# Layer-0 front end: a third rotation buffer for the transposed features, relocated scratch, and denser filler matmuls during the adjacency load

A Trainium2 kernel in raw Bass, reviewed for correctness before it was run.

## The reference

~~~python
import numpy as np
import jax
import jax.numpy as jnp
def _softmax(x, axis=-1):
    return jax.nn.softmax(x, axis=axis)
def _gelu(x):
    return jax.nn.gelu(x, approximate=True)
def _silu(x):
    return jax.nn.silu(x)
def _sigmoid(x):
    return jax.nn.sigmoid(x)
def _layernorm(x, axis=-1, eps=1e-05):
    m = jnp.mean(x, axis=axis, keepdims=True)
    v = jnp.var(x, axis=axis, keepdims=True)
    return (x - m) / jnp.sqrt(v + eps)
def _scatter_add(tgt, idx, src, axis=0):
    return tgt.at[idx].add(src)
def _segment_sum(src, seg, n):
    return jax.ops.segment_sum(src, seg, n)
kernel_name = 'mk_adj_preln_d4_adj_r2_de0d44'
def setup_inputs(seed: int=0):
    np.random.seed(seed)
    _w = jnp.asarray
    def _rec_inputs():
        import jax
        import jax.numpy as jnp
        _gk = jax.random.key(seed)
        x = -0.0002928 + 1 * jax.random.normal(jax.random.fold_in(_gk, 1), (2048, 256), jnp.float32)
        _w = (1.0 + jnp.arange(2048, dtype=jnp.float32)) ** (-0.5)
        _w = _w / _w.mean()
        _pij = jnp.clip(0.000976562 * _w[:, None] * _w[None, :], 0.0, 1.0)
        _a = jax.random.uniform(jax.random.fold_in(_gk, 2), (2048, 2048)) < _pij
        _a = jnp.logical_or(_a, jnp.eye(2048, dtype=bool))
        _af = _a.astype(jnp.float32)
        _af = _af * jax.random.uniform(jax.random.fold_in(_gk, 3), (2048, 2048), jnp.float32, 0.05, 1)
        adj = _af
        return (x, adj)
    x, adj = _rec_inputs()
    def _L0_gnn_setup():
        import jax, jax.numpy as jnp
        import numpy as np
        IN_F = 256
        OUT_F = 256
        N = 4096
        key = jax.random.key(seed)
        k1, k2, k3 = jax.random.split(key, 3)
        x = jax.random.normal(k1, (N, IN_F), dtype=jnp.float32)
        graph = jax.random.uniform(k2, (N, N), dtype=jnp.float32)
        std = float(np.sqrt(2.0 / (IN_F + OUT_F)))
        weight = jax.random.normal(k3, (IN_F, OUT_F), dtype=jnp.float32) * std
        bias = jnp.zeros((OUT_F,), dtype=jnp.float32)
        return {'x': x, 'graph': graph, 'weight': weight, 'bias': bias}
    _L0_gnn_all = _L0_gnn_setup()
    _L0_gnn_in = {k: v for k, v in _L0_gnn_all.items() if k in ('weight', 'bias')}
    del _L0_gnn_all
    def _L1_gnn_setup():
        import jax, jax.numpy as jnp
        import numpy as np
        N = 4096
        D = 256
        EPS = 1e-12
        key = jax.random.key(seed)
        k1, k2 = jax.random.split(key)
        cur = jax.random.normal(k1, (N, D), dtype=jnp.float32)
        incidence_m = jax.random.normal(k2, (N, N), dtype=jnp.float32)
        return {'cur': cur, 'incidence_m': incidence_m}
    _L1_gnn_all = _L1_gnn_setup()
    _L1_gnn_in = {k: v for k, v in _L1_gnn_all.items() if k in ()}
    del _L1_gnn_all
    def _L2_gnn_setup():
        import jax, jax.numpy as jnp
        import numpy as np
        N_HEADS = 4
        N_HIDDEN = 256
        SLOPE = 0.01
        NEG = -1000000000.0
        key = jax.random.key(seed)
        k1, k2, k3, k4 = jax.random.split(key, 4)
        N, F_IN = (4096, 256)
        h = jax.random.normal(k1, (N, F_IN), dtype=jnp.float32)
        W = jax.random.normal(k2, (F_IN, N_HIDDEN * N_HEADS), dtype=jnp.float32) * 0.05
        a = jax.random.normal(k3, (N_HEADS, 2 * N_HIDDEN, 1), dtype=jnp.float32) * 0.05
        adj_mat = jnp.where(jax.random.uniform(k4, (N, N)) < 0.01, 0.0, NEG).astype(jnp.float32)
        return {'h': h, 'adj_mat': adj_mat, 'W': W, 'a': a}
    _L2_gnn_all = _L2_gnn_setup()
    _L2_gnn_in = {k: v for k, v in _L2_gnn_all.items() if k in ('W', 'a')}
    del _L2_gnn_all
    def _L3_gnn_setup():
        import jax, jax.numpy as jnp
        import numpy as np
        def _bin_sign(v):
            return jnp.sign(v)
        def _bin_sign_z(v):
            return jnp.maximum(jnp.sign(v), 0.0)
        key = jax.random.key(seed)
        k1, k2, k3 = jax.random.split(key, 3)
        N, D_IN, D_OUT = (4096, 256, 256)
        x = jax.random.normal(k1, (N, D_IN), dtype=jnp.float32)
        support = jax.random.uniform(k2, (N, N), dtype=jnp.float32)
        weight = jax.random.normal(k3, (D_OUT, D_IN), dtype=jnp.float32)
        return {'x': x, 'support': support, 'weight': weight}
    _L3_gnn_all = _L3_gnn_setup()
    _L3_gnn_in = {k: v for k, v in _L3_gnn_all.items() if k in ('weight',)}
    del _L3_gnn_all
    return {'x': x, 'adj': adj, 'L0_gnn_weight': _L0_gnn_in['weight'], 'L0_gnn_bias': _L0_gnn_in['bias'], 'L2_gnn_W': _L2_gnn_in['W'], 'L2_gnn_a': _L2_gnn_in['a'], 'L3_gnn_weight': _L3_gnn_in['weight']}
def reference(x, adj, L0_gnn_weight, L0_gnn_bias, L2_gnn_W, L2_gnn_a, L3_gnn_weight):
    import jax
    import jax.numpy as jnp
    def _L0_gnn_ref(x, graph, weight, bias):
        import jax, jax.numpy as jnp
        import numpy as np
        IN_F = 256
        OUT_F = 256
        N = 4096
        gt = graph.T
        deg = jnp.sum(gt, axis=1)
        d_inv_sqrt = deg ** (-0.5)
        norm = d_inv_sqrt[:, None] * gt * d_inv_sqrt[None, :]
        h = x @ weight
        y = norm @ h + bias
        return y
    def _L1_gnn_ref(cur, incidence_m):
        import jax, jax.numpy as jnp
        import numpy as np
        N = 4096
        D = 256
        EPS = 1e-12
        mask = incidence_m > 0
        head = jax.lax.stop_gradient(mask.astype(incidence_m.dtype))
        head = head / jnp.maximum(jnp.sqrt(jnp.sum(head * head, axis=-1, keepdims=True)), EPS)
        inc = incidence_m + head
        edge_fea = inc @ cur
        edge_degree = jnp.sum(inc, axis=-1, keepdims=True)
        return edge_fea / edge_degree
    def _L2_gnn_ref(h, adj_mat, W, a):
        import jax, jax.numpy as jnp
        import numpy as np
        N_HEADS = 4
        N_HIDDEN = 256
        SLOPE = 0.01
        NEG = -1000000000.0
        N = h.shape[0]
        ht = (h @ W).reshape(N, N_HEADS, N_HIDDEN).transpose(1, 0, 2)
        a_src = a[:, :N_HIDDEN, 0]
        a_dst = a[:, N_HIDDEN:, 0]
        src = jnp.einsum('hnd,hd->hn', ht, a_src)
        dst = jnp.einsum('hnd,hd->hn', ht, a_dst)
        e = jax.nn.leaky_relu(src[:, :, None] + dst[:, None, :], SLOPE) + adj_mat[None]
        att = jax.nn.softmax(e, axis=-1)
        h_prime = jnp.einsum('hij,hjd->hid', att, ht)
        return h_prime.mean(axis=0)
    def _L3_gnn_ref(x, support, weight):
        import jax, jax.numpy as jnp
        import numpy as np
        def _bin_sign(v):
            return jnp.sign(v)
        def _bin_sign_z(v):
            return jnp.maximum(jnp.sign(v), 0.0)
        bw = _bin_sign(weight)
        ba = _bin_sign_z(x)
        xw = ba @ bw.T
        out = support @ xw
        return jax.nn.relu(out)
    h = jnp.maximum(_layernorm(x, axis=-1), 0.0)
    x = x + _L0_gnn_ref(h, adj, L0_gnn_weight, L0_gnn_bias)
    h = jnp.maximum(_layernorm(x, axis=-1), 0.0)
    x = x + _L1_gnn_ref(h, adj)
    h = jnp.maximum(_layernorm(x, axis=-1), 0.0)
    x = x + _L2_gnn_ref(h, adj, L2_gnn_W, L2_gnn_a)
    h = jnp.maximum(_layernorm(x, axis=-1), 0.0)
    x = x + _L3_gnn_ref(h, adj, L3_gnn_weight)
    return x
_drawn_inputs = setup_inputs
def setup_inputs(seed=0):
    import zlib
    import numpy as np
    out = dict(_drawn_inputs(seed))
    spreads = {'L0_gnn_bias': (0.0, 0.1)}
    factors = {}
    for name, (base, spread) in spreads.items():
        noise = np.random.default_rng([zlib.crc32(name.encode()), seed]).standard_normal(out[name].shape)
        drawn = base * np.exp(spread * noise) if base else spread * noise
        out[name] = jnp.asarray(drawn.astype(out[name].dtype))
    for name, factor in factors.items():
        out[name] = (out[name] * factor).astype(out[name].dtype)
    return out
~~~

## The kernel before

This version passed the check below.

Parts that the change does not touch are left out, as marked.

~~~python
from contextlib import ExitStack
import concourse.bass as bass
from concourse import mybir
F32 = mybir.dt.float32
F16 = mybir.dt.float16
ALU = mybir.AluOpType
ACT = mybir.ActivationFunctionType
AX_X = mybir.AxisListType.X
RMAX = bass.bass_isa.ReduceOp.max
P = 128
KB = 1024
ADJ_SCALE = 256.0
H_SCALE = 16.0
W_SCALE = 16.0
P_SCALE = 4096.0
LN_EPS = 1e-5
NORM_EPS = 1e-12
SLOPE = 0.01
def gnn_stack(nc, x_d, adj_d, w0_d, b0_d, w2_d, a2_d, w3_d, out_d):
    N, D = x_d.shape
    NB = N // P
    DC = D // P
    HEADS = a2_d.shape[0]
    HD = HEADS * D
    DE = D + 1
    DS = D + 2
    QB = 4
    NQ = NB // QB
    HALF = N // 2
    HBK = NB // 2
    TG = 4
    SLOTS = 6
    HALVES = 2 * NB
    XP = NB // 4
# ... lines 35 to 37 left out
    at_dram = nc.dram_tensor("adj_t_parts", (NB, P, 2 * N), F16, kind="Internal").ap()
    e_dram = nc.dram_tensor("exp_adj_t", (NB, NB, P, P), F32, kind="Internal").ap()
    u_dram = nc.dram_tensor("u_rows", (NB, HEADS, P), F32, kind="Internal").ap()
    with ExitStack() as ctx:
        def sb(name, shape, dt):
            return ctx.enter_context(nc.sbuf_tensor(name, shape, dt))
        def sem(name):
            return ctx.enter_context(nc.semaphore(name))
        x = sb("x", [P, NB, D], F32)
        ident = sb("ident", [P, P], F32)
        ident16 = sb("ident16", [P, P], F16)
        ones16 = sb("ones16", [P, P], F16)
        row_pair = sb("row_pair", [P, 2, D], F32)
        bias = row_pair[:, 0, :]
# ... lines 52 to 73 left out
        up_i = sb("up_i", [P, NB, HEADS], F32)
        neg_mean = sb("neg_mean", [P, QB], F32)
        inv_l = sb("inv_l", [P, 2, QB], F32)
        ARENA = 184 * KB + 512
        arena = sb("arena", [P, ARENA // 4], F32)
        def view(off, shape, dt):
            size = 4 if dt == F32 else 2
            n = 1
            for s in shape:
                n *= s
            words = (n * size + 3) // 4
            v = arena[:, off // 4:off // 4 + words]
            if dt == F16:
                v = v.bitcast(F16)
            if len(shape) == 1:
                return v
            names = " ".join("abcd"[:len(shape)])
            return v.rearrange(f"p ({names}) -> p {names}", **{"abcd"[k]: s for k, s in enumerate(shape)})
        nat = view(0, [NB, 2, NB, P], F16)
        G0 = 128 * KB
        g_hi = view(G0, [NB, D], F16)
        g_lo = view(G0 + 8 * KB, [NB, D], F16)
        w0_f = view(G0, [DC, D], F32)
        w0_hi = view(G0 + 2 * KB, [DC, D], F16)
        w0_lo = view(G0 + 3 * KB, [DC, D], F16)
        w3_f = view(G0 + 4 * KB, [DC, D], F32)
        w3_s = view(G0 + 6 * KB, [DC, D], F16)
        hrelu = view(G0 + 8 * KB, [2, D], F32)
        h0_t = view(G0 + 10 * KB, [2, 2 * DC, P], F16)
        H1 = 144 * KB
        hw = view(H1, [NB, D], F32)
        h1_hi = view(H1, [NB, DS], F16)
        h1_lo = view(H1 + NB * DS * 2, [NB, D], F16)
        STG = 162 * KB
        stage = view(STG, [4, HALF], F32)
        slots = [view(STG + 4 * KB * k, [HALF], F32) for k in range(5)] + [view(G0 + 12 * KB, [HALF], F32)]
        LN = 178 * KB
        ln_relu = view(LN, [2, D], F32)
        nat_max = view(LN + 2 * KB, [N], F16)
        HT = HEADS * NB * DS * 2
        H2T = 2 * HT + 48 * KB
        at = view(0, [2, 2, NB, P], F16)
        mask = view(16 * KB, [2, NB, P], F16)
        e_out = view(24 * KB, [2, NB, P], F32)
        w2_f = view(56 * KB, [DC, HD], F32)
        a_bc = view(64 * KB, [HEADS * 2 * D], F32)
        wa_junk = view(LN + 2 * KB, [D], F32)
        h2_hi = view(74 * KB, [2, D], F16)
        h2_lo = view(75 * KB, [2, D], F16)
        h2_t = view(H2T, [2 * DC, N], F16)
        w2_hi = view(H2T + 16 * KB, [DC, HD], F16)
        w2_lo = view(H2T + 20 * KB, [DC, HD], F16)
        ht_hi = view(0, [HEADS, NB, DS], F16)
        ht_lo = view(HT, [HEADS, NB, DS], F16)
        PR = 2 * HT
        prob = view(PR, [4, QB * P], F32)
        p_hi = view(PR + 8 * KB, [4, QB * P], F16)
        p_lo = view(PR + 12 * KB, [4, QB * P], F16)
        U = PR + 16 * KB
        u_bc = view(U, [HEADS, N], F32)
        RING3 = U + 32 * KB
        at3 = view(RING3, [4, 2, NB, P], F16)
        ba_loop = view(RING3 + 24 * KB, [QB, D], F16)
        bat_loop = view(RING3 + 26 * KB, [2, 2 * DC, P], F16)
        ba_tail = view(RING3 + 40 * KB, [QB, D], F16)
        bat_tail = view(RING3 + 42 * KB, [2, 2 * DC, P], F16)
        head_out = view(RING3 + 28 * KB, [QB, D], F32)
        xw = view(RING3 + 32 * KB, [NB, D], F16)
        up_t = view(RING3 + 32 * KB, [P], F32)
        e_in = view(RING3 + 40 * KB, [NB, QB * P], F32)
        EARLY = 4
        DINV_PIECES = ((0, 1), (1, 4), (4, 9), (9, NB))
        def row_slot(t):
            return 2 + (4 * t) // 3
        ps = ctx.enter_context(nc.psum_tensor("ps", [P, 8, 512], F32))
        def ps16(bank):
            return ps[:, bank, :].bitcast(F16)
        x_in = [sem(f"x_in{p}") for p in range(4)]
        w0_in = sem("w0_in")
        w3_in = sem("w3_in")
        w2_in = sem("w2_in")
        consts = sem("consts")
        ident_zero = sem("ident_zero")
        slot_in = [sem(f"slot_in{k}") for k in range(SLOTS)]
        half_in = [sem(f"half_in{k}") for k in range(4)]
        nat_hi_done = sem("nat_hi_done")
        nat_lo_done = sem("nat_lo_done")
        deg_done = sem("deg_done")
        max_made = sem("max_made")
        ht_ones = sem("ht_ones")
        sum4 = sem("sum4")
        dv = sem("dv")
        stats_done = sem("stats_done")
        rstd_done = sem("rstd_done")
        w3_signed = sem("w3_signed")
        w3_t_ps = sem("w3_t_ps")
        w3_t_done = sem("w3_t_done")
        w0_hi_done = sem("w0_hi_done")
        w0_lo_done = sem("w0_lo_done")
        relu0 = sem("relu0")
        h0_hi_done = sem("h0_hi_done")
        h0_lo_done = sem("h0_lo_done")
        h0_t_ps = sem("h0_t_ps")
        hw_ps = sem("hw_ps")
        hw_done = sem("hw_done")
        shift_done = sem("shift_done")
# ... lines 180 to 253 left out
        def _(sp):
# ... lines 255 to 270 left out
            def load_pass2(i, b, first):
                for s in range(2):
                    k = 2 * b + s
                    if first:
                        sp.wait_ge(nat_lo_done, HALVES)
                    else:
                        sp.wait_ge(t_ps, 2 * (4 * (i - 1) + k) + 2)
# ... lines 278 to 340 left out
        def _(pool):
            nc.gpsimd.memset(ident[:, :], 0.0).then_inc(ident_zero, 1)
            nc.gpsimd.memset(ones16[:, :], 1.0).then_inc(consts, 1)
            nc.gpsimd.memset(neg_half[:, :], -0.5).then_inc(consts, 1)
            pool.wait_ge(ident_zero, 1)
# ... lines 346 to 375 left out
            pool.wait_ge(dmax_part, 1)
            nc.gpsimd.partition_all_reduce(dmax[:, 1, :], dmax[:, 0, :], P, RMAX).then_inc(dmax_all, 1)
            for group in range(NQ * HEADS - 1):
                q = group // HEADS
                pool.wait_ge(head_scaled, (group + 1) * QB)
                nc.gpsimd.dma_start(x[:, QB * q:QB * (q + 1), :], head_out[:, :, :], accum_op=ALU.add
                                    ).then_inc(head_added, 16)
        @block.tensor
        def _(pe):
            mm = nc.tensor.matmul
            pe.wait_ge(consts, 4)
            def turn_w3():
                pe.wait_ge(w3_signed, 1)
                for c in range(DC):
                    for oc in range(DC):
                        ins = nc.tensor.transpose(ps16(5)[:, (c * DC + oc) * P:(c * DC + oc + 1) * P],
                                                  w3_s[:, oc, c * P:(c + 1) * P], ident16[:, :])
                ins.then_inc(w3_t_ps, 1)
            def degrees(n):
                j, s = n // 2, n % 2
                pe.wait_ge(nat_lo_done, n + 1)
                for a in range(s * HBK, (s + 1) * HBK):
                    for part in range(2):
                        ins = mm(ps[:, 4, a:a + 1], nat[:, a, part, j, :], ones16[:, 0:1], start=False,
                                 stop=(j == NB - 1 and part == 1), skip_group_check=True)
                return ins
            def h0_transposes(t):
                b = t % 2
                pe.wait_ge(relu0, t + 1)
                if t >= 2:
                    pe.wait_ge(h0_lo_done, t - 1)
                for c in range(DC):
                    ins = nc.tensor.transpose(ps[:, b, c * P:(c + 1) * P], hrelu[:, b, c * P:(c + 1) * P],
                                              ident[:, :])
                ins.then_inc(h0_t_ps, 1)
            def h0_products(t):
                b = t % 2
                pe.wait_ge(h0_lo_done, t + 1)
                if t == 0:
                    pe.wait_ge(w0_lo_done, 1)
                if t >= 2:
                    pe.wait_ge(hw_done, t - 1)
                n = 0
                for ha, wb in ((0, w0_hi), (0, w0_lo), (1, w0_hi)):
                    for c in range(DC):
                        ins = mm(ps[:, 2 + b, 0:D], h0_t[:, b, ha * DC + c, :], wb[:, c, :],
                                 start=(n == 0), stop=(n == 5))
                        n += 1
                ins.then_inc(hw_ps, 1)
            mm(ps[:, 4, 0:NB], ones16[:, :], zero16[:, :], start=True, stop=False, skip_group_check=True)
            def unread(count):
                for k in range(count):
                    mm(ps[:, 6, :], ones16[:, :], nat[:, 0, 0, 0:4, :], start=True, stop=True)
            for n in range(HALVES):
                for t in range(NB):
                    if row_slot(t) + 3 == n:
                        h0_products(t)
                    if row_slot(t) == n:
                        h0_transposes(t)
                ins = degrees(n)
                if n == SLOTS + 12:
                    turn_w3()
                if HALVES - 5 <= n < HALVES - 1:
                    unread(3)
            ins.then_inc(deg_done, 1)
            unread(6)
            def layer0(i, first, only=(0, 1)):
                for b in only:
                    ib = 2 * i + b
                    if not first:
                        pe.wait_ge(y_taken, 2 * i + b - 1)
                    for j in range(NB):
                        mm(ps[:, 2 + b, 0:D], nat[:, ib, 0, j, :], g_hi[:, j, :], start=(j == 0), stop=False)
                        mm(ps[:, 2 + b, 0:D], nat[:, ib, 0, j, :], g_lo[:, j, :], start=False, stop=False)
                        ins = mm(ps[:, 2 + b, 0:D], nat[:, ib, 1, j, :], g_hi[:, j, :], start=False,
                                 stop=(j == NB - 1))
                    ins.then_inc(y_ps, 1)
            for j in range(NB):
                pe.wait_ge(g_lo_done, j + 1)
                s, e = (j == 0), (j == NB - 1)
                for b in range(2):
                    mm(ps[:, 2 + b, 0:D], nat[:, b, 0, j, :], g_hi[:, j, :], start=s, stop=False)
                    mm(ps[:, 2 + b, 0:D], nat[:, b, 0, j, :], g_lo[:, j, :], start=False, stop=False)
                    ins = mm(ps[:, 2 + b, 0:D], nat[:, b, 1, j, :], g_hi[:, j, :], start=False, stop=e)
                    if e:
                        ins.then_inc(y_ps, 1)
            with nc.tensor.Fori(1, NB // 2 - 1) as i:
                layer0(i, False)
            def transpose_group(i, b, g, first):
                if g % 2 == 0:
                    k = 2 * b + g // 2
# ... lines 467 to 471 left out
                for a in range(TG):
                    jb = TG * g + a
                    ins = nc.tensor.transpose(ps[:, 4 + g % 2, a * P:(a + 1) * P],
                                              stage[:, 2 * b + g // 2, (jb % HBK) * P:(jb % HBK + 1) * P],
                                              ident[:, :])
                ins.then_inc(t_ps, 1)
            def products1(i, b, g, first):
# ... lines 479 to 482 left out
                for a in range(TG):
# ... lines 484 to 490 left out
                    s, e = (j == 0), (j == NB - 1)
                    mm(ps[:, 2 * b, 0:DE], at[:, b, 0, j, :], h1_hi[:, j, 0:DE], start=s, stop=False)
                    mm(ps[:, 2 * b, 0:D], at[:, b, 0, j, :], h1_lo[:, j, :], start=False, stop=False)
                    mm(ps[:, 2 * b, 0:DE], at[:, b, 1, j, :], h1_hi[:, j, 0:DE], start=False, stop=e)
                    mm(ps[:, 2 * b + 1, 0:D], mask[:, b, j, :], h1_lo[:, j, :], start=s, stop=False,
                       skip_group_check=True)
                    ins = mm(ps[:, 2 * b + 1, 0:DE], mask[:, b, j, :], h1_hi[:, j, 0:DE], start=False, stop=e,
                             skip_group_check=True)
                return ins
            def h2_transposes(t, b):
                pe.wait_ge(h2_hi_done, t + 1)
                pe.wait_ge(h2_lo_done, t + 1)
                for part, src in enumerate((h2_hi, h2_lo)):
                    for c in range(DC):
                        ins = nc.tensor.transpose(ps16(6)[:, (part * DC + c) * P:(part * DC + c + 1) * P],
                                                  src[:, b, c * P:(c + 1) * P], ident16[:, :])
                ins.then_inc(h2_t_ps, 1)
            def scores(t):
                pe.wait_ge(h2_t_done, t + 1)
                n = 0
                for ha, wb in ((0, wa_hi), (0, wa_lo), (1, wa_hi)):
                    for c in range(DC):
                        ins = mm(ps[:, 7, bass.ds(t * (2 * HEADS), 2 * HEADS)],
                                 h2_t[:, ha * DC + c, bass.ds(t * P, P)], wb[:, c, :], start=(n == 0),
                                 stop=(n == 5), skip_group_check=True)
                        n += 1
                ins.then_inc(sd_ps, 1)
# ... lines 518 to 562 left out
            nc.tensor.transpose(ps[0:HEADS * NB, 4, 0:P], up_i[:, :, :].rearrange("p t h -> p (t h)"),
                                ident[:, :]).then_inc(ut_ps, 1)
            with nc.tensor.Fori(1, NB // 2) as i:
                ht_block(i, False)
            def head_products(q, head, first):
                b = head % 2
                group = q * HEADS + head
                for j in range(NB):
# ... lines 571 to 581 left out
                    for r in range(QB):
# ... lines 583 to 586 left out
                        lo = p_lo[:, slot, r * P:(r + 1) * P]
                        mm(ps[:, bank, 0:DE], hi, ht_hi[:, head, j, 0:DE], start=s, stop=False)
                        mm(ps[:, bank, 0:DE], hi, ht_lo[:, head, j, 0:DE], start=False, stop=False)
                        ins = mm(ps[:, bank, 0:DE], lo, ht_hi[:, head, j, 0:DE], start=False, stop=e)
                    ins.then_inc(p_used, 1)
                    if not first and head == 2:
# ... lines 593 to 598 left out
            def binary_turn(q, pair, bank, ba):
                pe.wait_ge(ba_done, QB * q + 2 * pair + 2)
                for k in range(2 * DC):
                    ins = nc.tensor.transpose(ps16(bank)[:, k * P:(k + 1) * P],
                                              ba[:, 2 * pair + k // DC, (k % DC) * P:(k % DC + 1) * P],
                                              ident16[:, :])
                ins.then_inc(ba_t_ps, 1)
            def binary_product(q, pair, bank, bat):
                pe.wait_ge(ba_t_done, 2 * q + pair + 1)
                for k in range(2 * DC):
                    ins = mm(ps[:, bank, (k // DC) * D:(k // DC + 1) * D], bat[:, pair, k, :],
                             bw_t[:, k % DC, :], start=(k % DC == 0), stop=(k % DC == DC - 1))
                ins.then_inc(xw_ps, 1)
# ... lines 612 to 616 left out
            def layer3_products(k, blocks):
                for j in blocks:
                    mm(ps[:, k, 0:D], at3[:, k, 0, j, :], xw[:, j, :], start=(j == 0), stop=False)
                    ins = mm(ps[:, k, 0:D], at3[:, k, 1, j, :], xw[:, j, :], start=False, stop=(j == NB - 1))
                return ins
            pe.wait_ge(xw_done, 2 * (NQ - 1))
# ... lines 623 to 631 left out
            pe.wait_ge(xw_done, 2 * NQ)
            for k in range(4):
                layer3_products(k, range(NB - QB, NB)).then_inc(o_ps, 1)
            with nc.tensor.Fori(1, NB // 4) as i:
                for k in range(4):
                    pe.wait_ge(at3_in[k], 16 * (i + 1))
                    pe.wait_ge(o_done, 4 * (i - 1) + k + 1)
                    layer3_products(k, range(NB)).then_inc(o_ps, 1)
        @block.scalar
        def _(act):
            copy = ACT.Copy
            def adj_high(n):
                j, s = n // 2, n % 2
                act.wait_ge(slot_in[n % SLOTS], 16 * (n // SLOTS + 1))
                nc.scalar.activation(nat[:, s * HBK:(s + 1) * HBK, 0, j, :],
                                     slots[n % SLOTS].rearrange("p (a n) -> p a n", a=HBK), copy,
                                     scale=ADJ_SCALE).then_inc(nat_hi_done, 1)
            def h0_relu(t):
                if t % XP == 0:
                    act.wait_ge(shift_done, t // XP + 1)
                    act.wait_ge(rstd_done, t // XP + 1)
                if t >= 2:
                    act.wait_ge(h0_t_ps, t - 1)
                nc.scalar.activation(hrelu[:, t % 2, :], x[:, t, :], ACT.Relu, bias=neg_shift[:, t:t + 1],
                                     scale=rstd[:, t:t + 1]).then_inc(relu0, 1)
            def h0_high(t):
                act.wait_ge(h0_t_ps, t + 1)
                if t >= 2:
                    act.wait_ge(hw_ps, t - 1)
                nc.scalar.activation(h0_t[:, t % 2, 0:DC, :].rearrange("p a n -> p (a n)"),
                                     ps[:, t % 2, 0:D], copy).then_inc(h0_hi_done, 1)
            def hw_copy(t):
                act.wait_ge(hw_ps, t + 1)
                nc.scalar.activation(hw[:, t, :], ps[:, 2 + t % 2, 0:D], copy,
                                     scale=1.0 / (H_SCALE * W_SCALE)).then_inc(hw_done, 1)
            for n in range(HALVES):
                adj_high(n)
                if n == 2:
                    act.wait_ge(w0_in, 16)
                    nc.scalar.activation(w0_hi, w0_f, copy, scale=W_SCALE).then_inc(w0_hi_done, 1)
                for t in range(NB):
                    if row_slot(t) + 5 == n:
                        hw_copy(t)
                    if row_slot(t) + 1 == n:
                        h0_high(t)
                    if row_slot(t) - 1 == n:
                        h0_relu(t)
                if n == SLOTS + 14:
                    act.wait_ge(w3_t_ps, 1)
                    nc.scalar.activation(bw_t[:, :, :].rearrange("p c d -> p (c d)"), ps16(5)[:, 0:DC * D], copy
                                         ).then_inc(w3_t_done, 1)
            act.wait_ge(hw_done, NB)
            act.wait_ge(hw_ps, NB)
            for t in range(NB):
                for piece, (lo, hi) in enumerate(DINV_PIECES):
                    if t == lo:
                        act.wait_ge(dinv_done, piece + 1)
                nc.scalar.activation(g_hi[:, t, :], hw[:, t, :], copy,
                                     scale=dinv_in[:, t:t + 1]).then_inc(g_hi_done, 1)
            def h1_high(i, b):
                act.wait_ge(relu1, 2 * i + b + 1)
                act.wait_ge(rs1, 2 * i + b + 1)
                nc.scalar.activation(h1_hi[:, 2 * i + b, 0:D], ln_relu[:, b, :], copy,
                                     scale=rstd[:, bass.ds(2 * i + b, 1)]).then_inc(h1_hi_done, 1)
            with nc.scalar.Fori(0, NB // 2 - 1) as i:
                for b in range(2):
                    h1_high(i, b)
            def adj_t_group(i, b, g, first):
# ... lines 700 to 705 left out
                nc.scalar.activation(at[:, b, 0, TG * g:TG * g + TG, :].rearrange("p j n -> p (j n)"),
                                     ps[:, 4 + g % 2, :], copy, scale=ADJ_SCALE).then_inc(at_hi_done, 1)
                nc.scalar.activation(e_out[:, b, TG * g:TG * g + TG, :].rearrange("p j n -> p (j n)"),
                                     ps[:, 4 + g % 2, :], ACT.Exp, bias=amax[:, 2:3]).then_inc(e_done, 1)
            def h2_high(t, b):
                act.wait_ge(relu2, t + 1)
                act.wait_ge(rs2, t + 1)
                nc.scalar.activation(h2_hi[:, b, :], ln_relu[:, b, :], copy,
                                     scale=row_n[:, b, 7:8]).then_inc(h2_hi_done, 1)
            def h2_turned(t):
                act.wait_ge(h2_t_ps, t + 1)
                nc.scalar.activation(h2_t[:, :, bass.ds(t * P, P)],
                                     ps16(6)[:, 0:2 * DC * P].rearrange("p (a n) -> p a n", a=2 * DC), copy
                                     ).then_inc(h2_t_done, 1)
            act.wait_ge(amax_neg, 1)
            act.wait_ge(y_ps, NB - 3)
            for b in range(2):
                for g in (2 * b, 2 * b + 1):
                    adj_t_group(0, 0, g, True)
                h1_high(NB // 2 - 1, b)
            for g in range(NB // TG):
                adj_t_group(0, 1, g, True)
            act.wait_ge(w2_in, 32)
            act.wait_ge(y_ps, NB)
            nc.scalar.activation(w2_hi, w2_f, copy, scale=W_SCALE).then_inc(w2_hi_done, 1)
            def layer1(i):
                for b in range(2):
# ... lines 733 to 765 left out
            act.wait_ge(ut_ps, 1)
            nc.scalar.activation(up_t[0:HEADS * NB, :], ps[0:HEADS * NB, 4, 0:P], copy).then_inc(ut_done, 1)
            with nc.scalar.Fori(1, NB // 2 - 2) as i:
                ht_high(i)
            for pair in range(2):
                for j in (2 * pair, 2 * pair + 1):
                    act.wait_ge(p_done, j + 1)
                    nc.scalar.activation(p_hi[:, j, :], prob[:, j, :], copy).then_inc(p_hi_done, 1)
                ht_high(NB // 2 - 2 + pair)
            def scale_head(group, b, r):
# ... lines 776 to 783 left out
            def binary_input(part, q, r, ba):
                t = QB * q + r
                n = 3 * t
                if part == 1:
                    if q < NQ - 1:
                        act.wait_ge(head_added, 16 * (q + 1) * HEADS)
                    else:
                        act.wait_ge(head_scaled, NQ * HEADS * QB - QB + r + 1)
                    nc.scalar.activation(ba[:, r, :], x[:, t, :], copy, scale=-1.0 / D,
                                         accum_out=neg_mean[:, r:r + 1]).then_inc(ba_chain, 1)
                elif part == 2:
# ... lines 795 to 802 left out
            def binary_turned(q, pair, bat, bank=0):
                act.wait_ge(ba_t_ps, 2 * q + pair + 1)
                nc.scalar.activation(bat[:, pair, :, :].rearrange("p k n -> p (k n)"),
                                     ps16(bank + pair)[:, 0:2 * DC * P], copy).then_inc(ba_t_done, 1)
            def binary_out(q, pair, bank=2):
                act.wait_ge(xw_ps, 2 * q + pair + 1)
                nc.scalar.activation(xw[:, QB * q + 2 * pair:QB * q + 2 * pair + 2, :].rearrange("p t d -> p (t d)"),
                                     ps[:, bank + pair, :], copy, scale=1.0 / ADJ_SCALE).then_inc(xw_done, 1)
            def head_high(q, hp, b, first, norms=False, turns=False):
                head = 2 * hp + b
                group = q * HEADS + head
                for j in range(EARLY if first else 0, NB):
                    step = group * NB + j
                    act.wait_ge(p_done, step + 1)
                    if not (first and j < 4):
                        act.wait_ge(p_used, step - 3)
                    nc.scalar.activation(p_hi[:, j % 4, :], prob[:, j % 4, :], copy).then_inc(p_hi_done, 1)
                    if not first and 4 <= j < 4 + QB:
                        scale_head(group - 1, 1 - b, j - 4)
# ... lines 822 to 845 left out
        def _(dve):
# ... lines 847 to 854 left out
            def sign_w3():
                dve.wait_ge(w3_in, 32)
                link(v.tensor_scalar(w3_s, w3_f, 0.0, None, ALU.is_lt))
                v.scalar_tensor_tensor(w3_s, w3_f, 0.0, w3_s, ALU.is_gt, ALU.subtract).then_inc(w3_signed, 1)
            def x_stats(p):
                dve.wait_ge(x_in[p], 16)
                for t in range(XP * p, XP * p + XP):
                    ins = v.bn_stats(stats[:, t, :], x[:, t, :])
                link(ins)
                for t in range(XP * p, XP * p + XP):
                    ins = v.bn_aggr(mean_var[:, t, :], stats[:, t, :])
                link(ins)
                v.tensor_scalar(var_eps[:, XP * p:XP * p + XP], mean_var[:, XP * p:XP * p + XP, 1], LN_EPS,
                                H_SCALE ** -2, ALU.add, ALU.mult).then_inc(stats_done, 1)
            def x_shift(p):
                dve.wait_ge(rstd_done, p + 1)
                v.scalar_tensor_tensor(neg_shift[:, XP * p:XP * p + XP], mean_var[:, XP * p:XP * p + XP, 0], -1.0,
                                       rstd[:, XP * p:XP * p + XP], ALU.mult, ALU.mult).then_inc(shift_done, 1)
            def adj_low(n):
                j, s = n // 2, n % 2
                dve.wait_ge(nat_hi_done, n + 1)
                v.scalar_tensor_tensor(nat[:, s * HBK:(s + 1) * HBK, 1, j, :],
                                       slots[n % SLOTS].rearrange("p (a n) -> p a n", a=HBK), ADJ_SCALE,
                                       nat[:, s * HBK:(s + 1) * HBK, 0, j, :], ALU.mult, ALU.subtract
                                       ).then_inc(nat_lo_done, 1)
            def h0_low(t):
                dve.wait_ge(h0_hi_done, t + 1)
                v.tensor_tensor(h0_t[:, t % 2, DC:2 * DC, :].rearrange("p a n -> p (a n)"), ps[:, t % 2, 0:D],
                                h0_t[:, t % 2, 0:DC, :].rearrange("p a n -> p (a n)"), ALU.subtract
                                ).then_inc(h0_lo_done, 1)
            for p in range(4):
                x_stats(p)
            for n in range(HALVES):
                adj_low(n)
                if n in (0, 1):
                    x_shift(2 * n)
                    x_shift(2 * n + 1)
                if n == 4:
                    dve.wait_ge(w0_hi_done, 1)
                    v.scalar_tensor_tensor(w0_lo, w0_f, W_SCALE, w0_hi, ALU.mult, ALU.subtract
                                           ).then_inc(w0_lo_done, 1)
                if n == SLOTS + 11:
                    sign_w3()
                for t in range(NB):
                    if row_slot(t) + 2 == n:
                        h0_low(t)
            dve.wait_ge(deg_done, 1)
            v.tensor_scalar(deg[:, :], ps[:, 4, 0:NB], 2.0 ** -16, None, ALU.mult).then_inc(deg_copied, 1)
            dve.wait_ge(hw_done, NB)
            for t in range(NB):
                dve.wait_ge(g_hi_done, t + 1)
                v.scalar_tensor_tensor(g_lo[:, t, :], hw[:, t, :], dinv_in[:, t:t + 1], g_hi[:, t, :],
                                       ALU.mult, ALU.subtract).then_inc(g_lo_done, 1)
            dve.wait_ge(dinv_done, len(DINV_PIECES))
            v.tensor_scalar(dinv_out[:, :], dinv_in[:, :], 2.0 ** -16, None, ALU.mult).then_inc(dinv_scaled, 1)
            dve.wait_ge(dinv_scaled, 1)
# ... lines 911 to 914 left out
            def h1_low(t, b):
                dve.wait_ge(h1_hi_done, t + 1)
                v.scalar_tensor_tensor(h1_lo[:, t, :], ln_relu[:, b, :], rstd[:, bass.ds(t, 1)],
                                       h1_hi[:, t, 0:D], ALU.mult, ALU.subtract).then_inc(h1_lo_done, 1)
            def layer0(t, b, maxima, first=False):
                if maxima:
                    for m in range(2):
                        dve.wait_ge(max_made, 2 * t + m + 1)
                        v.tensor_tensor(nat_max, nat_max,
                                        nat[:, 2 * t + m, 0, :, :].rearrange("p a n -> p (a n)"), ALU.max
                                        ).then_inc(max_made, 1)
                v.tensor_tensor(x[:, t, :], x[:, t, :], bias, ALU.add).then_inc(dl, 1)
# ... lines 927 to 939 left out
                v.tensor_scalar(var_eps[:, bass.ds(t, 1)], mean_var[:, b, 1:2], LN_EPS, H_SCALE ** -2,
                                ALU.add, ALU.mult).then_inc(ve1, 1)
                v.tensor_scalar(ln_relu[:, b, :], x[:, t, :], mean_var[:, b, 0:1], 0.0, ALU.subtract,
                                ALU.max).then_inc(relu1, 1)
            def w2_a(c, heads):
                for h in heads:
                    for side in range(2):
                        k = side * HEADS + h
                        link(v.tensor_tensor_reduce(wa_junk, w2_f[:, c, h * D:(h + 1) * D],
                                                    a_bc[:, (2 * h + side) * D:(2 * h + side + 1) * D],
                                                    W_SCALE, 0.0, ALU.mult, ALU.add, wa[:, c, k:k + 1]))
            layer0(0, 0, True, True)
            layer0(1, 1, True)
            with nc.vector.Fori(1, NB // 4) as i:
                for b in range(2):
                    layer0(2 * i + b, b, True)
            dve.wait_ge(max_made, NB + 1)
            v.tensor_reduce(amax[:, 0:1], nat_max, AX_X, ALU.max).then_inc(amax_part, 1)
# ... lines 958 to 964 left out
            link(v.tensor_copy(wa_hi[:, :, :], wa[:, :, :]))
            v.tensor_tensor(wa_lo[:, :, :], wa[:, :, :], wa_hi[:, :, :], ALU.subtract).then_inc(wa_done, 1)
            dve.wait_ge(amax_all, 1)
            v.tensor_scalar(amax[:, 2:3], amax[:, 1:2], -1.0 / ADJ_SCALE, None, ALU.mult).then_inc(amax_neg, 1)
            def adj_t_group(i, b, g):
                n = 4 * (2 * i + b) + g
                dve.wait_ge(e_done, n + 1)
                v.scalar_tensor_tensor(at[:, b, 1, TG * g:TG * g + TG, :].rearrange("p j n -> p (j n)"),
                                       ps[:, 4 + g % 2, :], ADJ_SCALE,
                                       at[:, b, 0, TG * g:TG * g + TG, :].rearrange("p j n -> p (j n)"),
                                       ALU.mult, ALU.subtract).then_inc(at_lo_done, 1)
                v.tensor_scalar(mask[:, b, TG * g:TG * g + TG, :].rearrange("p j n -> p (j n)"),
                                ps[:, 4 + g % 2, :], 0.0, None, ALU.is_gt).then_inc(mask_done, 1)
# ... lines 978 to 1017 left out
            def h2_low(t, b):
                dve.wait_ge(h2_hi_done, t + 1)
                v.scalar_tensor_tensor(h2_lo[:, b, :], ln_relu[:, b, :], row_n[:, b, 7:8], h2_hi[:, b, :],
                                       ALU.mult, ALU.subtract).then_inc(h2_lo_done, 1)
            def layer1(i, b, low):
                steps = (row_counts, row_sums, row_norm, h2_low)
# ... lines 1024 to 1030 left out
            dve.wait_ge(w2_hi_done, 1)
            v.scalar_tensor_tensor(w2_lo, w2_f, W_SCALE, w2_hi, ALU.mult, ALU.subtract).then_inc(w2_lo_done, 1)
            with nc.vector.Fori(1, NB // 2) as i:
                for b in range(2):
# ... lines 1035 to 1046 left out
            dmax_bc = dmax[:, 1:2, :].broadcast_to([P, NB, HEADS])
            v.tensor_tensor(w_j[:, :, :], sd[:, :, HEADS:2 * HEADS], dmax_bc, ALU.subtract).then_inc(d_shift, 1)
            link(v.tensor_tensor(up_i[:, :, :], sd[:, :, 0:HEADS], dmax_bc, ALU.add))
            v.tensor_scalar(up_i[:, :, :], up_i[:, :, :], 0.0, None, ALU.max).then_inc(up_arg, 1)
# ... lines 1051 to 1058 left out
            v.scalar_tensor_tensor(ht_lo[:, :, :, D], vp_cols, H_SCALE * W_SCALE, ht_hi[:, :, :, D],
                                   ALU.mult, ALU.subtract).then_inc(ht_ones, 1)
            def numerators(q, h, j, step):
                if h == 0 and j % TG == 0:
# ... lines 1063 to 1069 left out
            def ht_low(i):
                for b in range(2):
                    for h in range(HEADS):
# ... lines 1073 to 1075 left out
                        v.scalar_tensor_tensor(ht_lo[:, h, 2 * i + b, 0:D],
                                               ps[:, 2 * b + h // 2, (h % 2) * D:(h % 2 + 1) * D],
                                               vp_j[:, 2 * i + b, h:h + 1], ht_hi[:, h, 2 * i + b, 0:D],
                                               ALU.mult, ALU.subtract).then_inc(ht_lo_done, 1)
            with nc.vector.Fori(0, NB // 2 - 2) as i:
                ht_low(i)
# ... lines 1082 to 1122 left out
_INS = ["x", "adj", "L0_gnn_weight", "L0_gnn_bias", "L2_gnn_W", "L2_gnn_a", "L3_gnn_weight"]
_OUT = ((2048, 256), "float32")
def kernel(**inputs):
# ... lines 1126 to 1131 left out
    for name in _INS:
        a = _np.ascontiguousarray(inputs[name])
        arrays[f"in_{name}_dram"] = a
        args.append(nc.dram_tensor(f"in_{name}_dram", a.shape, _mybir.dt.from_np(a.dtype),
                                   kind="ExternalInput").ap())
    args.append(nc.dram_tensor("out_dram", _OUT[0], _mybir.dt.from_np(_np.dtype(_OUT[1])),
# ... lines 1138 to 1142 left out
~~~

## The change

The change loosens the pipeline that turns normalised rows into `h0_t` and multiplies them by `w0` while the adjacency streams in. The transposed features and their PSUM banks now rotate over three buffers (`H0_BANK = (0, 1, 6)`) instead of two, so TensorE, ScalarE and VectorE wait on each other less. It also keeps the PE clock warm: 50 matmuls on `ones16` run before the PE's loop over the adjacency halves, and two result-less matmuls follow each adjacency half from the third one to the last but one. These fillers write to bank 7, because bank 6 now holds transposes.

~~~diff
--- before.py
+++ after.py
@@ -97,10 +97,10 @@
         w0_hi = view(G0 + 2 * KB, [DC, D], F16)
         w0_lo = view(G0 + 3 * KB, [DC, D], F16)
         w3_f = view(G0 + 4 * KB, [DC, D], F32)
         w3_s = view(G0 + 6 * KB, [DC, D], F16)
-        hrelu = view(G0 + 8 * KB, [2, D], F32)
-        h0_t = view(G0 + 10 * KB, [2, 2 * DC, P], F16)
+        hrelu = view(160 * KB, [2, D], F32)
+        h0_t = view(G0 + 8 * KB, [3, 2 * DC, P], F16)
         H1 = 144 * KB
         hw = view(H1, [NB, D], F32)
         h1_hi = view(H1, [NB, DS], F16)
         h1_lo = view(H1 + NB * DS * 2, [NB, D], F16)
@@ -141,8 +141,9 @@
         xw = view(RING3 + 32 * KB, [NB, D], F16)
         up_t = view(RING3 + 32 * KB, [P], F32)
         e_in = view(RING3 + 40 * KB, [NB, QB * P], F32)
         EARLY = 4
+        H0_BANK = (0, 1, 6)
         DINV_PIECES = ((0, 1), (1, 4), (4, 9), (9, NB))
         def row_slot(t):
             return 2 + (4 * t) // 3
         ps = ctx.enter_context(nc.psum_tensor("ps", [P, 8, 512], F32))
@@ -399,14 +400,14 @@
                         ins = mm(ps[:, 4, a:a + 1], nat[:, a, part, j, :], ones16[:, 0:1], start=False,
                                  stop=(j == NB - 1 and part == 1), skip_group_check=True)
                 return ins
             def h0_transposes(t):
-                b = t % 2
                 pe.wait_ge(relu0, t + 1)
-                if t >= 2:
-                    pe.wait_ge(h0_lo_done, t - 1)
+                if t >= 3:
+                    pe.wait_ge(h0_lo_done, t - 2)
                 for c in range(DC):
-                    ins = nc.tensor.transpose(ps[:, b, c * P:(c + 1) * P], hrelu[:, b, c * P:(c + 1) * P],
+                    ins = nc.tensor.transpose(ps[:, H0_BANK[t % 3], c * P:(c + 1) * P],
+                                              hrelu[:, t % 2, c * P:(c + 1) * P],
                                               ident[:, :])
                 ins.then_inc(h0_t_ps, 1)
             def h0_products(t):
                 b = t % 2
@@ -417,16 +418,18 @@
                     pe.wait_ge(hw_done, t - 1)
                 n = 0
                 for ha, wb in ((0, w0_hi), (0, w0_lo), (1, w0_hi)):
                     for c in range(DC):
-                        ins = mm(ps[:, 2 + b, 0:D], h0_t[:, b, ha * DC + c, :], wb[:, c, :],
+                        ins = mm(ps[:, 2 + b, 0:D], h0_t[:, t % 3, ha * DC + c, :], wb[:, c, :],
                                  start=(n == 0), stop=(n == 5))
                         n += 1
                 ins.then_inc(hw_ps, 1)
+            for k in range(50):
+                mm(ps[:, 7, 0:P], ones16[:, :], ones16[:, :], start=True, stop=True)
             mm(ps[:, 4, 0:NB], ones16[:, :], zero16[:, :], start=True, stop=False, skip_group_check=True)
             def unread(count):
                 for k in range(count):
-                    mm(ps[:, 6, :], ones16[:, :], nat[:, 0, 0, 0:4, :], start=True, stop=True)
+                    mm(ps[:, 7, :], ones16[:, :], nat[:, 0, 0, 0:4, :], start=True, stop=True)
             for n in range(HALVES):
                 for t in range(NB):
                     if row_slot(t) + 3 == n:
                         h0_products(t)
@@ -434,10 +437,10 @@
                         h0_transposes(t)
                 ins = degrees(n)
                 if n == SLOTS + 12:
                     turn_w3()
-                if HALVES - 5 <= n < HALVES - 1:
-                    unread(3)
+                if 2 <= n < HALVES - 1:
+                    unread(2)
             ins.then_inc(deg_done, 1)
             unread(6)
             def layer0(i, first, only=(0, 1)):
                 for b in only:
@@ -655,12 +658,12 @@
                 nc.scalar.activation(hrelu[:, t % 2, :], x[:, t, :], ACT.Relu, bias=neg_shift[:, t:t + 1],
                                      scale=rstd[:, t:t + 1]).then_inc(relu0, 1)
             def h0_high(t):
                 act.wait_ge(h0_t_ps, t + 1)
-                if t >= 2:
-                    act.wait_ge(hw_ps, t - 1)
-                nc.scalar.activation(h0_t[:, t % 2, 0:DC, :].rearrange("p a n -> p (a n)"),
-                                     ps[:, t % 2, 0:D], copy).then_inc(h0_hi_done, 1)
+                if t >= 3:
+                    act.wait_ge(hw_ps, t - 2)
+                nc.scalar.activation(h0_t[:, t % 3, 0:DC, :].rearrange("p a n -> p (a n)"),
+                                     ps[:, H0_BANK[t % 3], 0:D], copy).then_inc(h0_hi_done, 1)
             def hw_copy(t):
                 act.wait_ge(hw_ps, t + 1)
                 nc.scalar.activation(hw[:, t, :], ps[:, 2 + t % 2, 0:D], copy,
                                      scale=1.0 / (H_SCALE * W_SCALE)).then_inc(hw_done, 1)
@@ -878,10 +881,11 @@
                                        nat[:, s * HBK:(s + 1) * HBK, 0, j, :], ALU.mult, ALU.subtract
                                        ).then_inc(nat_lo_done, 1)
             def h0_low(t):
                 dve.wait_ge(h0_hi_done, t + 1)
-                v.tensor_tensor(h0_t[:, t % 2, DC:2 * DC, :].rearrange("p a n -> p (a n)"), ps[:, t % 2, 0:D],
-                                h0_t[:, t % 2, 0:DC, :].rearrange("p a n -> p (a n)"), ALU.subtract
+                v.tensor_tensor(h0_t[:, t % 3, DC:2 * DC, :].rearrange("p a n -> p (a n)"),
+                                ps[:, H0_BANK[t % 3], 0:D],
+                                h0_t[:, t % 3, 0:DC, :].rearrange("p a n -> p (a n)"), ALU.subtract
                                 ).then_inc(h0_lo_done, 1)
             for p in range(4):
                 x_stats(p)
             for n in range(HALVES):
~~~

## The check

The check is the build for the chip, then a run in the instruction-level simulator with its race detector on. The run must end, and the outputs must be finite and agree with the reference within bounds. The ways it can end:

A. it passes
B. a data race: two accesses to the same memory (SBUF, PSUM or DRAM) that nothing orders, a PSUM bank conflict among them
C. a semaphore race: a wait that different increments can meet, or an increment or clear that is not ordered with a wait and can change what the wait sees
D. deadlock or hang: instructions wait on each other for ever, whether the build finds the cycle, the simulator stops, or the run times out
E. NaN or inf turns up in an output or on the way
F. wrong values: finite, but they differ from the reference by more than the check allows
G. a read of memory that was never written or still holds another tile's data, or an access out of bounds
H. the build refuses the kernel: no space, an operand or instruction that the hardware rules do not allow, or a check of the builder such as low-precision accumulation
I. the chip stops the program with an error

## The review, before the run

**Filler matmuls reading `nat` (least trusted).** `unread` reads `nat[:, 0, 0, 0:4, :]`. The view is `[NB, 2, NB, P]`, indexed block `a`, part, row group `j`, column, so `0:4` selects row groups j = 0..3. `adj_high(n)` writes `nat[:, s * HBK:(s + 1) * HBK, 0, j, :]` with `j, s = n // 2, n % 2`. The four slices read for a = 0 are therefore produced by n = 0, 2, 4 and 6.

The old guard, `HALVES - 5 <= n`, first called `unread` at n = 27, behind `pe.wait_ge(nat_lo_done, n + 1)` = 28, so all four slices were complete. The new guard is `2 <= n`. At n = 2 the PE has seen only `nat_lo_done >= 3`, which covers `adj_high(0..2)`, that is j = 0 and 1.

- j = 2 at n = 2: `adj_high(4)` waits only for `slot_in[4]`. ACT's previous link to the PE is `h0_high(0)` at n = 3, which needs `h0_t_ps >= 1`. The PE gives that before `degrees(2)` and `unread`. Nothing orders the ACT write against the PE read, in either direction.
- n = 3 repeats this: `nat_lo_done >= 4` still does not cover `adj_high(4)`.
- j = 3 at n = 2: before reaching `adj_high(6)`, ACT must pass `h0_high(1)` at its n = 4, which needs `h0_t_ps >= 2`. The PE gives that at n = 3, after this `unread`. So j = 3 is certainly unwritten here and the simulator supplies NaN.
- j = 3 at n = 4 and 5: `adj_high(6)` follows `h0_high(2)` (`h0_t_ps >= 3`, given at the start of PE n = 4). Neither `unread(2)` at n = 4 nor the one at n = 5 is ordered with it.
- From n = 6 on, `nat_lo_done >= 7` covers all four slices.

The product goes to bank 7 and is never used, so the final numbers would not suffer. The access itself is still an unordered SBUF read/write pair between PE and ACT, and part of it reads unwritten bytes. Which complaint comes first depends on whether `adj_high(4)` or the first filler runs first, and on whether NaN is checked at the matmul.

**Three-deep rotation.** Safe.
- PSUM: `h0_transposes(t)` waits `h0_lo_done >= t - 2`, so `h0_low(t-3)` has read its bank. `h0_low` itself follows `h0_hi_done`, so ACT's read is over too.
- SBUF: `h0_high(t)` waits `hw_ps >= t - 2`, so the product of t-3 has finished with `h0_t[t % 3]`.
- All three users index `t % 3` and `H0_BANK[t % 3]` alike. `hw` banks 2 and 3 stay on `t % 2` with their `hw_done` wait.

**`hrelu`, still two deep.** `h0_relu(t)` keeps `h0_t_ps >= t - 1`, so transposes t-2 are done. Safe.

**Placement.**
- `h0_t` takes 3 KB, 136 to 139 KB. `slots[5]` starts at 140 KB and `w3_s` ends at 135 KB.
- `g_lo` overlaps `h0_t`, but it follows `hw_done >= NB`, after every product.
- `hrelu` takes 160 to 162 KB, between `hw` (ends at 160) and slot 0 (starts at 162).
- `h1_lo` runs 64 bytes past 160 KB, but it is written only long after the last `h0_hi_done` wait on DVE. Safe.

**Banks 6 and 7.** Among the shown later users are `h2_transposes` and `scores`, both PE writes in program order behind the fillers. `scores` opens each group with `start=(n == 0)`. Bank 4's degree accumulation and bank 5's `turn_w3` are not disturbed.

**Warm-up matmuls.** They follow `pe.wait_ge(consts, 4)` and read only `ones16`, at [128,128] into 128 columns. Legal.

**Semaphore counts and deadlock.** No increment is added or removed, and the two changed waits are weaker. No new cycle.

**Numerics.** The arithmetic of the real path is unchanged.

Chances: A 3%, B 52%, C 1%, D 1%, E 19%, F 1%, G 21%, H 1%, I 1%.

Forecast: B.

## The result

The version read memory that it had not written, or went out of bounds.

~~~text
RuntimeError: Attempt to read data for sbuf tensor arena (id: 36) accessed memory that's partially uninitialized
~~~

## The repair

A later version passed the same check. Against the failing version:

~~~diff
--- before.py
+++ after.py
@@ -422,19 +422,20 @@
                         ins = mm(ps[:, 2 + b, 0:D], h0_t[:, t % 3, ha * DC + c, :], wb[:, c, :],
                                  start=(n == 0), stop=(n == 5))
                         n += 1
                 ins.then_inc(hw_ps, 1)
             for k in range(50):
                 mm(ps[:, 7, 0:P], ones16[:, :], ones16[:, :], start=True, stop=True)
             mm(ps[:, 4, 0:NB], ones16[:, :], zero16[:, :], start=True, stop=False, skip_group_check=True)
             def unread(count):
                 for k in range(count):
-                    mm(ps[:, 7, :], ones16[:, :], nat[:, 0, 0, 0:4, :], start=True, stop=True)
+                    mm(ps[:, 7, :].rearrange("p (a n) -> p a n", a=4), ones16[:, :], nat[:, 0:4, 0, 0, :],
+                       start=True, stop=True)
             for n in range(HALVES):
                 for t in range(NB):
                     if row_slot(t) + 3 == n:
                         h0_products(t)
                     if row_slot(t) == n:
                         h0_transposes(t)
                 ins = degrees(n)
                 if n == SLOTS + 12:
                     turn_w3()
~~~

## Why

The fault lies where an existing read meets a new guard. The read in `unread` is `nat[:, 0, 0, 0:4, :]`: block 0, high part, row groups j = 0 to 3. The change moved only its output, from bank 6 to bank 7. The guard went from `if HALVES - 5 <= n < HALVES - 1:` to `if 2 <= n < HALVES - 1:`.

The four row groups are written by `adj_high(n)`, which sets `j, s = n // 2, n % 2`. Block 0 belongs to s = 0, so j = 0, 1, 2 and 3 come from n = 0, 2, 4 and 6. A wait on `nat_lo_done` covers the read from a count of 7 on.

`degrees(n)` runs just before the filler and waits `pe.wait_ge(nat_lo_done, n + 1)`. `HALVES` is 32, so under the old guard the first filler came at n = 27 behind a count of 28. Under the new guard the first comes at n = 2 behind a count of 3, which covers j = 0 and 1 only.

In every schedule j = 3 is missing at that first filler:

- `row_slot(1)` is 3, so ScalarE runs `h0_high(1)` in its trip n = 4, before `adj_high(6)`. It waits `act.wait_ge(h0_t_ps, t + 1)`, a count of 2.
- TensorE gives the second `h0_t_ps` increment in `h0_transposes(1)`, at its own n = 3.
- That stands after the filler of n = 2 in TensorE's order. So `adj_high(6)` cannot have run yet.

No earlier write to these first 1024 bytes of `arena` is shown. Part of the operand is written and part is not, which fits "accessed memory that's partially uninitialized" on `arena`. Up to n = 5 nothing guarantees j = 3, and up to n = 3 nothing guarantees j = 2. From n = 6 the wait covers all four.

The repair reads `nat[:, 0:4, 0, 0, :]` instead: blocks 0 to 3 of row group 0. `adj_high(0)` writes all of these, because it fills blocks 0 to `HBK` - 1 = 7 for j = 0. `adj_low(0)` follows it through `nat_hi_done` and gives the first `nat_lo_done`. The count of 3 held by the PE at n = 2 is more than enough, and no later trip of the adjacency loop writes those bytes. This is a cure: the bytes are written, and the read is ordered after the write. It also removes the unordered pair between `adj_high(4)` and the early fillers.

The `rearrange` on `ps[:, 7, :]` gives the output the same [P, 4, 128] shape as the operand. It does not bear on the fault, and nothing shown tells whether the build needs it. The third buffer, `H0_BANK`, the moved `hrelu` and `h0_t`, the 50 warm-up matmuls, the move to bank 7 and the new guard all stay in the version that passed.

The message names only `arena`, not the instruction. That the filler is the reader follows from the count and from a repair that alters nothing else. Whether the race detector would have objected to j = 2 had the read been allowed is not settled.

## On a chip

By the code shown, probably only the checker objects: the filler's product lands in bank 7, and the next shown user, `scores`, opens each group with `start=(n == 0)`, which by the Trainium skill's PSUM page clears the bits and overwrites. On a chip the filler would multiply stale or half-written bytes and the product would be discarded. This rests on the code and that page; it was not run on a chip, and a reader of bank 7 in the lines left out cannot be excluded.

## The review in hindsight

The review named the cause but chose another letter: it forecast B and gave G 21%. It counted the writers of the four slices correctly and even proved the deciding fact, "So j = 3 is certainly unwritten here".

What follows at once, "and the simulator supplies NaN", stops short: it leaves the unwritten read to go through with a bad value, while in this run the simulator refused it.

The review then wrote "Which complaint comes first depends on whether `adj_high(4)` or the first filler runs first, and on whether NaN is checked at the matmul." But its own argument for j = 3 holds in either order of `adj_high(4)`. The unwritten read is present at the first filler whatever the schedule does, while the race on j = 2 is only a missing order that the run may or may not expose first. An unwritten read present in every schedule should have outweighed a race that might not be reported first.

The rest stands: the rotation, the placement and the semaphore counts it closed as safe are all unchanged in the version that passed.

## What to carry to other kernels

When an instruction is allowed to run in earlier trips of a loop, list every slice it reads, find the trip that writes each one, and compare the largest with the semaphore count held at the new first trip. A matmul whose result nobody uses still reads its operands, and the simulator refuses unwritten bytes there too. Look for a filler operand whose writes are covered by a wait already held at its first trip, and check that nothing rewrites it meanwhile. When one read has both an unwritten part and an unordered part, ask whether the unwritten part is unwritten in every schedule.
